# A change to a kernel

A Trainium2 kernel in raw Bass. Each change is traced through the code before it is run; then its result is given, and at the end why.

## The inputs

From the reference program:

~~~python
kernel_name = 'mk_vit_tower_cls_d1_tok_img1024_r4_055836'
~~~

The reference program's inputs, by name, type and shape:

~~~text
x: float32 [32, 3, 96, 96]
cls_tok: float32 [1, 1, 256]
L0_tok_cls_token: float32 [1, 1, 256]
L0_tok_cls_pos_embedding: float32 [1, 1, 256]
L0_tok_ln1_g: float32 [768]
L0_tok_ln1_b: float32 [768]
L0_tok_W: float32 [768, 256]
L0_tok_bias: float32 [256]
L0_tok_ln2_g: float32 [256]
L0_tok_ln2_b: float32 [256]
L0_attn_wq: float32 [256, 256]
L0_attn_bq: float32 [256]
L0_attn_wk: float32 [256, 256]
L0_attn_bk: float32 [256]
L0_attn_wv: float32 [256, 256]
L0_attn_bv: float32 [256]
L0_attn_wo: float32 [256, 256]
L0_attn_bo: float32 [256]
L0_attn_wfq: float32 [256, 256]
L0_attn_bfq: float32 [256]
L0_attn_wfg: float32 [256, 256]
L0_attn_bfg: float32 [256]
L0_attn_up: float32 [16, 1, 16]
L0_attn_uz: float32 [16, 1, 16]
L0_ffn_gate_w: float32 [256, 8]
L0_ffn_gate_b: float32 [8]
L0_ffn_expert_w: float32 [8, 256, 512]
L0_ffn_expert_b: float32 [8, 512]
L0_ffn_out_w: float32 [512, 256]
L0_ffn_out_b: float32 [256]
~~~

## The kernel

This version passes the check below. Parts that the changes do not touch are left out, as marked.

~~~python
import numpy as np
import concourse.bass as bass
from concourse import mybir
from concourse.alu_op_type import AluOpType as ALU
from contextlib import ExitStack
F32 = mybir.dt.float32
F32R = mybir.dt.float32r
U32 = mybir.dt.uint32
ACT = mybir.ActivationFunctionType
AX = mybir.AxisListType
BATCH, CH, IMG, PATCH = 32, 3, 96, 16
GRID = IMG // PATCH
DIM = 256
PDIM = CH * PATCH * PATCH
KC = DIM // 128
PC = PDIM // 128
SEQ = GRID * GRID + 2
HEADS, HD = 16, 16
HH = HEADS // 2
EXPERTS, HID = 8, 512
HC = HID // 128
IMGS = 3
TOK = IMGS * SEQ
TILES = -(-BATCH // IMGS)
EPS = 1e-5
PAIR = 2 * SEQ
HALF = HH * SEQ
ROOT2 = float(np.sqrt(2.0))
C_ID, C_PE, C_J, C_MASK, C_IOTA, C_SEL = 0, 128, 384, 992, 993, 1001
C_END = C_SEL + TOK
L_G1, L_B1, L_BQ, L_BK, L_BFQ, L_BFG, L_BV = 0, 6, 12, 14, 16, 18, 20
L_UPZ, L_GATE, L_EB = 22, 86, 102
L_END = L_EB + HC * EXPERTS
R_BIAS, R_G2, R_BO, R_OB, R_GB = 0, 256, 512, 768, 1024
R_END = 1032
def vit_tower(nc, x, w_patch, w_attn, w_exp, w_out, consts, cols, rows, heads4, out):
    es = ExitStack()
    with es:
        def sb(name, shape, dt=F32):
            return es.enter_context(nc.sbuf_tensor(name, shape, dt))
        def sem(name):
            return es.enter_context(nc.semaphore(name))
        cst = sb("cst", [128, C_END])
        col = sb("col", [128, L_END])
        row = sb("row", [TOK, R_END])
# ... lines 46 to 50 left out
        wa_hi = sb("wa_hi", [128, 6, KC, DIM], F32R)
        wa_lo = sb("wa_lo", [128, 6, KC, DIM], F32R)
        WQ, WK, WV, WFQ, WO, WFG = range(6)
# ... lines 54 to 57 left out
        fold_hi = sb("fold_hi", [128, EXPERTS, KC, DIM], F32R)
        fold_lo = sb("fold_lo", [128, EXPERTS, KC, DIM], F32R)
        fold_bias = sb("fold_bias", [EXPERTS, DIM])
        jmat = sb("jmat", [4 * HEADS, HEADS * SEQ], F32R)
        bias1 = sb("bias1", [TOK, DIM])
        extra = sb("extra", [TOK, DIM])
        bias_o = sb("bias_o", [TOK, DIM])
# ... lines 65 to 80 left out
        gamma2 = sb("gamma2", [TOK, DIM])
# ... lines 82 to 84 left out
        st3 = sb("st3", [TOK, 6])
        mv3 = sb("mv3", [TOK, 2])
        ve3 = sb("ve3", [TOK, 1])
        rs3 = sb("rs3", [TOK, 1])
        hn = sb("hn", [TOK, DIM])
        hT_hi = sb("hT_hi", [128, KC, TOK], F32R)
        hT_lo = sb("hT_lo", [128, KC, TOK], F32R)
        q = sb("q", [128, KC, TOK])
        q_hi = sb("q_hi", [128, KC, IMGS, TOK], F32R)
        q_lo = sb("q_lo", [128, KC, IMGS, TOK], F32R)
        k = sb("k", [128, KC, TOK])
        k_s = sb("k_s", [128, 2, KC, TOK], F32R)
        k_bd = sb("k_bd", [128, 2 * KC, HH, TOK], F32R)
        v_s = sb("v_s", [TOK, 2, HH, 2, HD])
        v_bd = sb("v_bd", [PAIR, IMGS, DIM])
        gsum = sb("gsum", [128, KC, IMGS])
        glo_hi = sb("glo_hi", [128, KC, IMGS], F32R)
        glo_lo = sb("glo_lo", [128, KC, IMGS], F32R)
        cth = sb("cth", [128, KC, TOK])
        epz = sb("epz", [TOK, 2 * HEADS])
        epz1 = sb("epz1", [TOK, HEADS])
        rp = sb("rp", [TOK, HEADS])
        sp = sb("sp", [TOK, 2 * HEADS])
        sp4 = sb("sp4", [TOK, 4 * HEADS], F32R)
        spT = sb("spT", [4 * HEADS, TOK], F32R)
        sq = sb("sq", [TOK, HEADS, SEQ])
# ... lines 111 to 125 left out
        un = sb("un", [TOK, DIM])
        uT_hi = sb("uT_hi", [128, KC, TOK], F32R)
        uT_lo = sb("uT_lo", [128, KC, TOK], F32R)
        logit = sb("logit", [TOK, EXPERTS])
        top = sb("top", [TOK, 8])
        topi = sb("topi", [TOK, 8], U32)
        topf = sb("topf", [TOK, 1])
        hot = sb("hot", [TOK, EXPERTS])
        hotT = sb("hotT", [EXPERTS, TOK])
        acc = sb("acc", [TOK, 2, DIM])
        biases = sb("biases", [TOK, DIM])
        res = sb("res", [TOK, DIM])
        bank = [es.enter_context(nc.psum_tensor(f"bank{i}", [128, 512], F32)) for i in range(8)]
        ident = cst[:, C_ID:C_ID + 128]
        idtok = cst[0:TOK, C_ID:C_ID + TOK]
# ... lines 141 to 146 left out
        ebT = col[:, L_EB:L_EB + HC * EXPERTS].rearrange("p (k n) -> p k n", k=HC)
        done = {name: sem("s_" + name) for name in """ld_cst ld_col ld_row ld_head4 ld_wp ld_wa ld_wout
            zeros nhalf bias_cols wp_hi wp_lo wa_hi wa_lo gate_hi gate_lo jmat
            mm_bias1 mm_bias_o mm_extra mm_fb bias1 bias_o extra gamma2 fold_bias
            mm_fold fold_hi fold_lo
            ld_x st1 mv1 ve1 rs1 xn mm_xT xT_hi xT_lo mm_y y st2 mv2 ve2 rs2 yg h h_res
            st3 mv3 ve3 rs3 hn mm_hT hT_hi hT_lo mm_q q q_hi q_lo mm_k k k_hi k_lo k_bd
            mm_v v_s v_bd gsum glo_hi glo_lo mm_c cth mm_pz epz epz1 rp sps spn sp_hi sp_lo mm_spT spT
            mm_g mm_s sq sc smax sd ex ssum rsum pr mm_pT pT mm_ctx ctx_hi ctx_lo mm_o h2
            st4 mv4 ve4 rs4 un mm_uT uT_hi uT_lo mm_lg logit top topi topf hot mm_f acc
            mm_hotT hotT mm_fbias biases res stored""".split()}
        ld_wexp = [sem(f"s_ld_wexp{n}") for n in range(2)]
        block = es.enter_context(nc.Block())
        def free(eng, semaphore, n):
            if not (isinstance(n, int) and n <= 0):
                eng.wait_ge(semaphore, n)
        def flat(t):
            return t.rearrange("p c t -> p (c t)")
        def diag(t, j):
            base = t[:, j, 0, 0:SEQ]
            return bass.AP(base.tensor, base.offset, [base.ap[0], [TOK + SEQ, IMGS], [1, SEQ]])
        def images(t, j):
            return t[:, j, :].rearrange("p (g t) -> p g t", g=IMGS)
        def wait_apart(eng, semaphore, n, settled):
            if not isinstance(n, int):
                eng.wait_ge(settled, 1)
            eng.wait_ge(semaphore, n)
        def has_next(i):
            return not (isinstance(i, int) and i >= TILES - 1)
        def run(eng, iteration):
            iteration(0, True, False, False)
            iteration(1, True, True, False)
            iteration(2, True, True, True)
            with eng.Fori(3, TILES - 2) as i:
                iteration(i, True, True, True)
            iteration(TILES - 2, True, True, True)
            iteration(TILES - 1, True, True, True)
            iteration(TILES, False, True, True)
            iteration(TILES + 1, False, False, True)
        @block.sync
        def _(sync):
            sync.dma_start(xt[:], x[0:TOK, :]).then_inc(done["ld_x"], 16)
            sync.dma_start(wp[:], w_patch).then_inc(done["ld_wp"], 16)
            sync.wait_ge(done["xn"], 1)
            sync.dma_start(xt[:], x[TOK:2 * TOK, :]).then_inc(done["ld_x"], 16)
            sync.dma_start(wa[:], w_attn).then_inc(done["ld_wa"], 16)
            def load_experts(n):
                if n >= 2:
                    sync.wait_ge(done["mm_fold"], 2 * n - 2)
                at = 2 * (n % 2)
                sync.dma_start(wexp[:, :, at:at + 2, :], w_exp[:, :, 2 * n:2 * n + 2, :]).then_inc(ld_wexp[n % 2], 16)
            load_experts(0)
            load_experts(1)
            def iteration(i, a, b, c):
                if a:
                    if isinstance(i, int) and i == 0:
                        load_experts(2)
                        load_experts(3)
                    if isinstance(i, int) and i == 0:
                        sync.wait_ge(done["zeros"], 4)
                    sync.wait_ge(done["k_lo"], i + 1)
                    free(sync, done["smax"], i)
                    for hd in range(HH):
                        part = slice(hd * HD, (hd + 1) * HD)
                        sync.dma_start(
                            k_bd[part, :, hd, :].bitcast(F32),
                            k_s[part].rearrange("p a k t -> p (a k) t").bitcast(F32)).then_inc(done["k_bd"], 16)
                    if not (isinstance(i, int) and i >= TILES - 2):
                        patches = x[bass.ds((i + 2) * TOK, TOK), :]
                        sync.wait_ge(done["xn"], i + 2)
                        sync.dma_start(xt[:], patches).then_inc(done["ld_x"], 16)
                    free(sync, done["mm_ctx"], i)
                    sync.wait_ge(done["v_s"], i + 1)
                    for g in range(IMGS):
                        for par in range(2):
                            sync.dma_start(v_bd[par * SEQ:(par + 1) * SEQ, g, :],
                                           v_s[g * SEQ:(g + 1) * SEQ, par].rearrange("p a b d -> p (a b d)"))\
                                .then_inc(done["v_bd"], 16)
                if c:
                    sync.wait_ge(done["res"], i - 1)
                    sync.dma_start(out[bass.ds((i - 2) * TOK, TOK), :], res[:]).then_inc(done["stored"], 16)
            run(sync, iteration)
            sync.wait_ge(done["stored"], 16 * TILES)
        @block.gpsimd
        def _(pool):
            pool.dma_start(cst[:], consts).then_inc(done["ld_cst"], 16)
            pool.memset(nhalf[:], -0.5).then_inc(done["nhalf"], 1)
            pool.memset(q_hi[:].bitcast(F32), 0.0).then_inc(done["zeros"], 1)
            pool.memset(q_lo[:].bitcast(F32), 0.0).then_inc(done["zeros"], 1)
            pool.memset(v_s[:], 0.0).then_inc(done["zeros"], 1)
            pool.memset(k_bd[:].bitcast(F32), 0.0).then_inc(done["zeros"], 1)
            pool.wait_ge(done["nhalf"], 1)
            def rstd(out_ap, in_ap, ready, result, n):
                pool.wait_ge(ready, n)
                pool.tensor_tensor(out_ap, in_ap, nhalf[:], ALU.pow).then_inc(result, 1)
            rstd(rs1[:], ve1[:], done["ve1"], done["rs1"], 1)
            def iteration(i, a, b, c):
                if a:
                    rstd(rs2[:], ve2[:], done["ve2"], done["rs2"], i + 1)
                    rstd(rs3[:], ve3[:], done["ve3"], done["rs3"], i + 1)
                if b:
                    pool.wait_ge(done["smax"], i)
                    pool.tensor_tensor(sd[:], sc[:], smax[:].unsqueeze(2).to_broadcast([TOK, HEADS, SEQ]),
                                       ALU.subtract).then_inc(done["sd"], 1)
                if b:
                    pool.wait_ge(done["rsum"], i)
                    free(pool, done["mm_pT"], 2 * (i - 1))
                    pool.tensor_tensor(pr[:], ex[:], rsum[:].unsqueeze(2).to_broadcast([TOK, HEADS, SEQ]),
                                       ALU.mult).then_inc(done["pr"], 1)
                if a:
                    pool.wait_ge(done["q_hi"], i + 1)
                    for j in range(KC):
                        pool.tensor_tensor(diag(q_lo, j), images(q, j), diag(q_hi, j).bitcast(F32),
                                           ALU.subtract).then_inc(done["q_lo"], 1)
                    if has_next(i):
                        rstd(rs1[:], ve1[:], done["ve1"], done["rs1"], i + 2)
                if b:
                    rstd(rs4[:], ve4[:], done["ve4"], done["rs4"], i)
                if a:
                    if isinstance(i, int) and i == 0:
                        pool.wait_ge(done["bias_o"], 1)
                    pool.wait_ge(done["h"], i + 1)
                    free(pool, done["h2"], i)
                    pool.tensor_tensor(h_res[:], h[:], bias_o[:], ALU.add).then_inc(done["h_res"], 1)
            run(pool, iteration)
        @block.scalar
        def _(act):
            act.dma_start(col[:], cols).then_inc(done["ld_col"], 16)
# ... lines 275 to 288 left out
            def fold_hi_part(e0, e1):
                for e in range(e0, e1):
                    act.wait_ge(done["mm_fold"], e + 1)
                    act.copy(fold_hi[:, e].rearrange("p k d -> p (k d)"), bank[2 + e % 2][:, :]).then_inc(done["fold_hi"], 1)
            def patches_hi(n, tile):
                act.wait_ge(done["mm_xT"], 2 * tile + n + 1)
                if n == 0:
                    free(act, done["mm_y"], tile)
                act.copy(flat(xT_hi[:, 3 * n:3 * n + 3, :]), bank[n][:, 0:3 * TOK]).then_inc(done["xT_hi"], 1)
            def iteration(i, a, b, c):
                first = isinstance(i, int) and i == 0
                def exponentials():
                    act.wait_ge(done["sd"], i)
                    free(act, done["pr"], i - 1)
                    act.activation(ex[:], sd[:], ACT.Exp).then_inc(done["ex"], 1)
# ... lines 304 to 332 left out
                    free(act, done["mm_fbias"], i - 2)
                    act.copy(hotT[:], bank[7][0:EXPERTS, 0:TOK]).then_inc(done["hotT"], 1)
                if a:
                    act.wait_ge(done["mm_q"], i + 1)
                    if first:
                        act.wait_ge(done["bias_cols"], 2)
                        act.wait_ge(done["zeros"], 4)
                    for m in range(KC):
                        ins = act.activation(q[:, m, :], bank[0][:, m * TOK:(m + 1) * TOK], ACT.Identity,
                                             bias=col[:, L_BQ + m:L_BQ + m + 1])
                    ins.then_inc(done["q"], 1)
                    act.wait_ge(done["q"], i + 1)
                    for m in range(KC):
                        ins = act.copy(diag(q_hi, m), images(q, m))
                    ins.then_inc(done["q_hi"], 1)
                if c:
                    act.wait_ge(done["mm_fbias"], i - 1)
                    free(act, done["res"], i - 2)
                    act.copy(biases[:], bank[6][0:TOK, 0:DIM]).then_inc(done["biases"], 1)
                if a:
                    act.wait_ge(done["mm_k"], i + 1)
                    for m in range(KC):
                        ins = act.activation(k[:, m, :], bank[1][:, m * TOK:(m + 1) * TOK], ACT.Identity,
                                             bias=bk4[:, m:m + 1], scale=0.25)
                    ins.then_inc(done["k"], 1)
                    act.wait_ge(done["k"], i + 1)
                    free(act, done["k_bd"], 16 * HH * i)
                    act.copy(k_s[:, 0], k[:]).then_inc(done["k_hi"], 1)
                    act.wait_ge(done["mm_v"], i + 1)
                    free(act, done["v_bd"], 6 * 16 * i)
                    pv = bank[0][0:TOK, 0:DIM].rearrange("p (a b d) -> p a b d", a=HH, b=2)
                    for par in range(2):
                        ins = act.copy(v_s[:, par, :, par, :], pv[:, :, par, :])
                    ins.then_inc(done["v_s"], 1)
                if b:
                    for n in range(2):
                        act.wait_ge(done["mm_pT"], 2 * (i - 1) + n + 1)
                        if n == 0:
                            free(act, done["mm_ctx"], i - 1)
                        act.copy(flat(pT[:, n * HH // 2:(n + 1) * HH // 2, :]), bank[6 + n][0:PAIR, 0:HH // 2 * TOK])\
                            .then_inc(done["pT"], 1)
                if a:
                    act.wait_ge(done["mm_c"], i + 1)
                    for m in range(KC):
                        ins = act.activation(cth[:, m, :], bank[1][:, m * TOK:(m + 1) * TOK], ACT.Tanh, bias=bf[:, m:m + 1])
                    ins.then_inc(done["cth"], 1)
                if b:
# ... lines 380 to 390 left out
        def _(pe):
            def mm3(o, left, right):
                last = len(left) - 1
                for n, ((lh, ll), (rh, rl)) in enumerate(zip(left, right)):
                    pe.matmul(o, lh, rh, start=(n == 0), stop=False)
                    pe.matmul(o, lh, rl, start=False, stop=False)
                    ins = pe.matmul(o, ll, rh, start=False, stop=(n == last))
                return ins
# ... lines 399 to 417 left out
            def fold(e0, e1):
                for e in range(e0, e1):
                    pe.wait_ge(ld_wexp[e // 2 % 2], 16 * (e // 4 + 1))
                    if e >= 2:
                        pe.wait_ge(done["fold_lo"], e - 1)
                    for m in range(KC):
                        for j in range(HC):
                            ins = pe.matmul(bank[2 + e % 2][:, m * DIM:(m + 1) * DIM],
                                            wexp[:, j, e % 4, m * 128:(m + 1) * 128], wout[:, j, :],
                                            start=(j == 0), stop=(j == HC - 1))
                    ins.then_inc(done["mm_fold"], 1)
            def transpose_patches(n, tile):
                pe.wait_ge(done["xn"], tile + 1)
                for j in range(3):
                    ins = pe.transpose(bank[n][:, j * TOK:(j + 1) * TOK],
                                       xn[:, (3 * n + j) * 128:(3 * n + j + 1) * 128], idtok)
                ins.then_inc(done["mm_xT"], 1)
            def iteration(i, a, b, c):
                first = isinstance(i, int) and i == 0
                hT = [(hT_hi[:, j, :], hT_lo[:, j, :]) for j in range(KC)]
                uT = [(uT_hi[:, j, :], uT_lo[:, j, :]) for j in range(KC)]
                def weights(which, m):
                    return [tuple(w[:, which, j, m * 128:(m + 1) * 128] for w in (wa_hi, wa_lo)) for j in range(KC)]
                def project(bk, which, result):
                    for m in range(KC):
                        ins = mm3(bank[bk][:, m * TOK:(m + 1) * TOK], weights(which, m), hT)
                    ins.then_inc(result, 1)
                def experts(n):
                    for e in (2 * n, 2 * n + 1):
                        ins = mm3(bank[2 + n % 2][0:TOK, (e % 2) * DIM:(e % 2 + 1) * DIM], uT,
                                  [(fold_hi[:, e, j, :], fold_lo[:, e, j, :]) for j in range(KC)])
                    ins.then_inc(done["mm_f"], 1)
# ... lines 450 to 462 left out
                    pe.transpose(bank[7][0:4 * HEADS, 0:TOK], sp4[:].bitcast(F32), idtok).then_inc(done["mm_spT"], 1)
                if c:
                    pe.wait_ge(done["un"], i - 1)
                    for j in range(KC):
                        ins = pe.transpose(bank[2][:, j * TOK:(j + 1) * TOK], un[:, j * 128:(j + 1) * 128], idtok)
                    ins.then_inc(done["mm_uT"], 1)
                if b:
                    pe.wait_ge(done["spT"], i)
                    for n in range(2):
                        pe.matmul(bank[6 + n][0:TOK, 0:HALF], spT[:], jmat[:, n * HALF:(n + 1) * HALF],
                                  start=True, stop=True).then_inc(done["mm_g"], 1)
                    pe.wait_ge(done["k_bd"], 16 * HH * i)
                    free(pe, done["h2"], i - 1)
                    for n in range(2):
                        o = bank[4 + n][0:TOK, 0:HALF].rearrange("p (a b) -> p a b", a=HH)
                        keys = [tuple(k_bd[:, KC * w + n, :, g * SEQ:(g + 1) * SEQ] for w in range(2))
                                for g in range(IMGS)]
                        mm3(o, [(q_hi[:, n, g, :], q_lo[:, n, g, :]) for g in range(IMGS)],
                            keys).then_inc(done["mm_s"], 1)
                if c:
                    pe.wait_ge(done["uT_lo"], i - 1)
                    free(pe, done["acc"], EXPERTS * (i - 2))
                    if isinstance(i, int) and i == 2:
                        pe.wait_ge(done["fold_lo"], EXPERTS)
                    mm3(bank[3][0:TOK, 0:EXPERTS], uT,
                        [(gate_hi[:, j, :], gate_lo[:, j, :]) for j in range(KC)]).then_inc(done["mm_lg"], 1)
                    experts(0)
                if isinstance(i, int) and i < 2:
                    fold(4 * i, 4 * i + 4)
                if a:
                    pe.wait_ge(done["hn"], i + 1)
                    for j in range(KC):
                        ins = pe.transpose(bank[0][:, j * TOK:(j + 1) * TOK], hn[:, j * 128:(j + 1) * 128], idtok)
                    ins.then_inc(done["mm_hT"], 1)
                if c:
                    pe.wait_ge(done["logit"], i - 1)
                    experts(1)
                    pe.wait_ge(done["hot"], i - 1)
                    pe.transpose(bank[7][0:EXPERTS, 0:TOK], hot[:], idtok).then_inc(done["mm_hotT"], 1)
                if a:
                    if first:
                        pe.wait_ge(done["wa_lo"], 6)
                    pe.wait_ge(done["hT_lo"], i + 1)
                    project(0, WQ, done["mm_q"])
                if c:
                    pe.wait_ge(done["hotT"], i - 1)
                    pe.matmul(bank[6][0:TOK, 0:DIM], hotT[:], fold_bias[:], start=True, stop=True)\
                        .then_inc(done["mm_fbias"], 1)
                if a:
                    project(1, WK, done["mm_k"])
                    pe.wait_ge(done["q"], i + 1)
                    mm3(bank[0][0:TOK, 0:DIM], hT, [(wa_hi[:, WV, j, :], wa_lo[:, WV, j, :]) for j in range(KC)])\
                        .then_inc(done["mm_v"], 1)
                if b:
                    if c:
                        pe.wait_ge(done["biases"], i - 1)
                    pe.wait_ge(done["pr"], i)
# ... lines 520 to 522 left out
                            ins = pe.transpose(bank[6 + n][0:PAIR, j * TOK:(j + 1) * TOK], pair, idtok)
                        ins.then_inc(done["mm_pT"], 1)
                if a:
                    pe.wait_ge(done["k"], i + 1)
                    pe.wait_ge(done["q_lo"], KC * (i + 1))
                    pe.wait_ge(done["glo_lo"], i + 1)
                    both = [tuple(diag(t, j) for t in (q_hi, q_lo)) for j in range(KC)] + \
                        [tuple(t[:, j, :].unsqueeze(2).to_broadcast([128, IMGS, SEQ]) for t in (glo_hi, glo_lo))
                         for j in range(KC)]
                    for m in range(KC):
                        o = bank[1][:, m * TOK:(m + 1) * TOK].rearrange("p (g t) -> p g t", g=IMGS)
                        ins = mm3(o, weights(WFQ, m) + weights(WFG, m), both)
                    ins.then_inc(done["mm_c"], 1)
                if b:
                    pe.wait_ge(done["pT"], 2 * i)
                    pe.wait_ge(done["v_bd"], 6 * 16 * i)
# ... lines 539 to 544 left out
                                            pT[:, j, g * SEQ:(g + 1) * SEQ], start=True, stop=True)
                    ins.then_inc(done["mm_ctx"], 1)
                if a:
                    if has_next(i):
                        pe.wait_ge(done["v_s"], i + 1)
                        transpose_patches(0, i + 1)
                    pe.wait_ge(done["cth"], i + 1)
                    for j in range(KC):
# ... lines 553 to 570 left out
        def _(dve):
            def stats(in_ap, st, s_st, mv, s_mv, ve, s_ve, n):
                dve.bn_stats(st, in_ap).then_inc(s_st, 1)
                wait_apart(dve, s_st, n, done["ve1"])
                dve.bn_aggr(mv[:], st).then_inc(s_mv, 1)
                dve.wait_ge(s_mv, n)
                dve.tensor_scalar(ve[:], mv[:, 1:2], EPS, None, ALU.add).then_inc(s_ve, 1)
            def normalise(o, in_ap, mv, rs, s_rs, n, result):
                dve.wait_ge(s_rs, n)
                dve.tensor_scalar(o, in_ap, mv[:, 0:1], rs[:], ALU.subtract, ALU.mult).then_inc(result, 1)
            def ln1(n):
                dve.wait_ge(done["ld_x"], 16 * n)
                for c in range(2):
                    ins = dve.bn_stats(st1[:, c, :], xt[:, c * 384:(c + 1) * 384])
                ins.then_inc(done["st1"], 1)
                wait_apart(dve, done["st1"], n, done["ve1"])
                dve.bn_aggr(mv1[:], st1[:].rearrange("p a b -> p (a b)")).then_inc(done["mv1"], 1)
                dve.wait_ge(done["mv1"], n)
                dve.tensor_scalar(ve1[:], mv1[:, 1:2], EPS, None, ALU.add).then_inc(done["ve1"], 1)
# ... lines 590 to 605 left out
            dve.tensor_tensor(extra[:], bank[6][0:TOK, 0:DIM], pe_pos, ALU.add).then_inc(done["extra"], 1)
            dve.tensor_scalar(gamma2[:], row[:, R_G2:R_G2 + DIM], patch_mask, None, ALU.mult).then_inc(done["gamma2"], 1)
# ... lines 608 to 618 left out
                dve.wait_ge(done["mm_fb"], 1)
                dve.tensor_tensor(fold_bias[:], bank[7][0:EXPERTS, 0:DIM], row[0:EXPERTS, R_OB:R_OB + DIM], ALU.add)\
                    .then_inc(done["fold_bias"], 1)
            def fold_lo_part(e0, e1):
                for e in range(e0, e1):
                    dve.wait_ge(done["fold_hi"], e + 1)
                    o, hi = (t[:, e].rearrange("p k d -> p (k d)") for t in (fold_lo, fold_hi))
                    dve.tensor_tensor(o, bank[2 + e % 2][:, :], hi.bitcast(F32), ALU.subtract).then_inc(done["fold_lo"], 1)
            def split_lo(t_lo, t_hi, psum, s_hi, n, result):
                dve.wait_ge(s_hi, n)
                dve.tensor_tensor(t_lo, psum, t_hi.bitcast(F32), ALU.subtract).then_inc(result, 1)
            def patches_lo(n, tile):
                split_lo(flat(xT_lo[:, 3 * n:3 * n + 3, :]), flat(xT_hi[:, 3 * n:3 * n + 3, :]),
                         bank[n][:, 0:3 * TOK], done["xT_hi"], 2 * tile + n + 1, done["xT_lo"])
            def iteration(i, a, b, c):
                first = isinstance(i, int) and i == 0
                def experts(n):
                    dve.wait_ge(done["mm_f"], 4 * (i - 2) + n + 1)
                    for e in (2 * n, 2 * n + 1):
                        psum = bank[2 + n % 2][0:TOK, (e % 2) * DIM:(e % 2 + 1) * DIM]
                        which = 1 if e in (3, 5, 7) else 0
                        before = acc[:, which, :]
                        if e == 0:
                            before = h2[:]
                        elif e == 3:
                            dve.wait_ge(done["biases"], i - 1)
                            before = biases[:]
                        else:
                            dve.wait_ge(done["acc"], EXPERTS * (i - 2) + (e if e <= 2 else e - 1))
                        dve.scalar_tensor_tensor(acc[:, which, :], psum, hot[:, e:e + 1], before,
                                                 ALU.mult, ALU.add).then_inc(done["acc"], 1)
                def scores(n):
                    dve.wait_ge(done["mm_s"], 2 * (i - 1) + n + 1)
                    dve.wait_ge(done["sq"], 2 * (i - 1) + n + 1)
                    dve.tensor_tensor(flat(sc[:, n * HH:(n + 1) * HH, :]), bank[4 + n][0:TOK, 0:HALF],
                                      flat(sq[:, n * HH:(n + 1) * HH, :]), ALU.subtract).then_inc(done["sc"], 1)
# ... lines 655 to 688 left out
                    fold_lo_part(4 * i, 4 * i + 4)
                if c:
                    dve.wait_ge(done["mm_lg"], i - 1)
                    dve.tensor_tensor(logit[:], bank[3][0:TOK, 0:EXPERTS], row[:, R_GB:R_GB + EXPERTS], ALU.add)\
                        .then_inc(done["logit"], 1)
                    wait_apart(dve, done["logit"], i - 1, done["ve1"])
                    dve.max(top[:], logit[:]).then_inc(done["top"], 1)
# ... lines 696 to 717 left out
                if c:
                    experts(1)
                if a:
                    dve.wait_ge(done["gsum"], i + 1)
                    dve.tensor_scalar(glo_hi[:], gsum[:], 1.0 / SEQ, None, ALU.mult).then_inc(done["glo_hi"], 1)
                    dve.wait_ge(done["glo_hi"], i + 1)
                    dve.scalar_tensor_tensor(glo_lo[:], gsum[:], 1.0 / SEQ, glo_hi[:].bitcast(F32),
                                             ALU.mult, ALU.subtract).then_inc(done["glo_lo"], 1)
                    dve.wait_ge(done["k_hi"], i + 1)
                    dve.tensor_tensor(k_s[:, 1], k[:], k_s[:, 0].bitcast(F32), ALU.subtract).then_inc(done["k_lo"], 1)
# ... lines 728 to 743 left out
                    dve.tensor_scalar(epz1[:], epz[:, HEADS:2 * HEADS], 1.0, None, ALU.add).then_inc(done["epz1"], 1)
                    dve.tensor_scalar(sp[:, 0:HEADS], epz[:, 0:HEADS], 1.0, ROOT2 / SEQ, ALU.add, ALU.mult)\
                        .then_inc(done["sps"], 1)
                if b:
                    dve.wait_ge(done["h2"], i)
                    stats(h2[:], st4[:], done["st4"], mv4, done["mv4"], ve4, done["ve4"], i)
                if a:
# ... lines 751 to 753 left out
                    dve.wait_ge(done["rp"], i + 1)
                    dve.scalar_tensor_tensor(sp[:, HEADS:2 * HEADS], sp[:, 0:HEADS], -float(SEQ), rp[:],
                                             ALU.mult, ALU.mult).then_inc(done["spn"], 1)
                if a and has_next(i):
                    patches_lo(1, i + 1)
                if a:
                    dve.wait_ge(done["spn"], i + 1)
                    dve.tensor_copy(sp4[:, 0:2 * HEADS], sp[:]).then_inc(done["sp_hi"], 1)
# ... lines 762 to 765 left out
                    normalise(un[:], h2[:], mv4, rs4, done["rs4"], i, done["un"])
                if c:
                    experts(3)
                    dve.wait_ge(done["acc"], EXPERTS * (i - 1))
                    free(dve, done["stored"], 16 * (i - 2))
                    dve.tensor_tensor(res[:], acc[:, 0, :], acc[:, 1, :], ALU.add).then_inc(done["res"], 1)
            run(dve, iteration)
def _constants():
    c = np.zeros((128, C_END), np.float32)
    c[:, C_ID:C_ID + 128] = np.eye(128)
    omega = np.arange(DIM // 4, dtype=np.float32) / np.float32(DIM // 4 - 1)
    omega = (np.float32(1.0) / np.float32(10000.0) ** omega).astype(np.float32)
    yy, xx = np.meshgrid(np.arange(GRID), np.arange(GRID), indexing="ij")
    yo = yy.reshape(-1)[:, None].astype(np.float32) * omega[None]
    xo = xx.reshape(-1)[:, None].astype(np.float32) * omega[None]
    pe = np.concatenate((np.sin(xo), np.cos(xo), np.sin(yo), np.cos(yo)), axis=1)
    for g in range(IMGS):
        c[g * SEQ + 2:(g + 1) * SEQ, C_PE:C_PE + DIM] = pe
        c[g * SEQ + 2:(g + 1) * SEQ, C_MASK] = 1.0
        c[0, C_SEL + g * SEQ + 2:C_SEL + (g + 1) * SEQ] = 1.0
        c[1, C_SEL + g * SEQ] = 1.0
        c[2:4, C_SEL + g * SEQ + 1] = 1.0
    for hd in range(HEADS):
        at = slice(C_J + hd * SEQ, C_J + (hd + 1) * SEQ)
        for part in range(2):
            c[2 * HEADS * part + hd, at] = np.arange(SEQ)
            c[2 * HEADS * part + HEADS + hd, at] = 1.0
    c[:, C_IOTA:C_IOTA + EXPERTS] = np.arange(EXPERTS)
    return c
def kernel(**inputs):
# ... lines 796 to 802 left out
    def chunks(w):
        return w.reshape(-1, 128, *w.shape[1:]).swapaxes(0, 1)
    def patch_order(w):
        return w.reshape(PATCH * PATCH, CH, *w.shape[1:]).swapaxes(0, 1).reshape(PDIM, *w.shape[1:])
# ... lines 807 to 831 left out
    args = [nc.dram_tensor(k, v.shape, F32, kind="ExternalInput").ap() for k, v in arrays.items()]
    args.append(nc.dram_tensor("out", (TILES * TOK, DIM), F32, kind="ExternalOutput").ap())
# ... lines 834 to 837 left out
~~~

## The check

Each version is built for the chip and then run in the instruction-level simulator with its race detector on. The run must end, and the outputs must be finite and agree with the reference within bounds. A version can fail by a data race, a semaphore race, a deadlock, NaN or inf, wrong values, a read of memory that it has not written, or a refusal by the build. The simulator fills memory that was never written with NaN and refuses most reads of bytes that still belong to an earlier tile.

## Change 1, to the kernel above

~~~diff
--- before.py
+++ after.py
@@ -58,6 +58,8 @@
         fold_hi = sb("fold_hi", [128, EXPERTS, KC, DIM], F32R)
         fold_lo = sb("fold_lo", [128, EXPERTS, KC, DIM], F32R)
         fold_bias = sb("fold_bias", [EXPERTS, DIM])
+        fbias_hi = sb("fbias_hi", [EXPERTS, DIM], F32R)
+        fbias_lo = sb("fbias_lo", [EXPERTS, DIM], F32R)
         jmat = sb("jmat", [4 * HEADS, HEADS * SEQ], F32R)
         bias1 = sb("bias1", [TOK, DIM])
         extra = sb("extra", [TOK, DIM])
@@ -89,17 +91,20 @@
         hn = sb("hn", [TOK, DIM])
         hT_hi = sb("hT_hi", [128, KC, TOK], F32R)
         hT_lo = sb("hT_lo", [128, KC, TOK], F32R)
+        qk = sb("qk", [TOK, 2, DIM])
         q = sb("q", [128, KC, TOK])
-        q_hi = sb("q_hi", [128, KC, IMGS, TOK], F32R)
-        q_lo = sb("q_lo", [128, KC, IMGS, TOK], F32R)
+        q_hi = sb("q_hi", [128, KC, TOK], F32R)
+        q_lo = sb("q_lo", [128, KC, TOK], F32R)
+        q_bd = sb("q_bd", [128, 2 * KC, IMGS, TOK], F32R)
         k = sb("k", [128, KC, TOK])
         k_s = sb("k_s", [128, 2, KC, TOK], F32R)
         k_bd = sb("k_bd", [128, 2 * KC, HH, TOK], F32R)
         v_s = sb("v_s", [TOK, 2, HH, 2, HD])
         v_bd = sb("v_bd", [PAIR, IMGS, DIM])
         gsum = sb("gsum", [128, KC, IMGS])
-        glo_hi = sb("glo_hi", [128, KC, IMGS], F32R)
-        glo_lo = sb("glo_lo", [128, KC, IMGS], F32R)
+        glo_hi = sb("glo_hi", [128, KC, IMGS, SEQ], F32R)
+        glo_lo = sb("glo_lo", [128, KC, IMGS, SEQ], F32R)
+        craw = sb("craw", [TOK, DIM])
         cth = sb("cth", [128, KC, TOK])
         epz = sb("epz", [TOK, 2 * HEADS])
         epz1 = sb("epz1", [TOK, HEADS])
@@ -131,7 +136,7 @@
         topi = sb("topi", [TOK, 8], U32)
         topf = sb("topf", [TOK, 1])
         hot = sb("hot", [TOK, EXPERTS])
-        hotT = sb("hotT", [EXPERTS, TOK])
+        hotT = sb("hotT", [EXPERTS, TOK], F32R)
         acc = sb("acc", [TOK, 2, DIM])
         biases = sb("biases", [TOK, DIM])
         res = sb("res", [TOK, DIM])
@@ -147,11 +152,11 @@
         ebT = col[:, L_EB:L_EB + HC * EXPERTS].rearrange("p (k n) -> p k n", k=HC)
         done = {name: sem("s_" + name) for name in """ld_cst ld_col ld_row ld_head4 ld_wp ld_wa ld_wout
             zeros nhalf bias_cols wp_hi wp_lo wa_hi wa_lo gate_hi gate_lo jmat
-            mm_bias1 mm_bias_o mm_extra mm_fb bias1 bias_o extra gamma2 fold_bias
+            mm_bias1 mm_bias_o mm_extra mm_fb bias1 bias_o extra gamma2 fold_bias fbias_hi fbias_lo
             mm_fold fold_hi fold_lo
             ld_x st1 mv1 ve1 rs1 xn mm_xT xT_hi xT_lo mm_y y st2 mv2 ve2 rs2 yg h h_res
-            st3 mv3 ve3 rs3 hn mm_hT hT_hi hT_lo mm_q q q_hi q_lo mm_k k k_hi k_lo k_bd
-            mm_v v_s v_bd gsum glo_hi glo_lo mm_c cth mm_pz epz epz1 rp sps spn sp_hi sp_lo mm_spT spT
+            st3 mv3 ve3 rs3 hn mm_hT hT_hi hT_lo mm_qk qt kt q q_hi q_lo q_bd mm_k k k_hi k_lo k_bd
+            mm_v v_s v_bd gsum glo_hi glo_lo mm_c craw mm_cT cth mm_pz epz epz1 rp sps spn sp_hi sp_lo mm_spT spT
             mm_g mm_s sq sc smax sd ex ssum rsum pr mm_pT pT mm_ctx ctx_hi ctx_lo mm_o h2
             st4 mv4 ve4 rs4 un mm_uT uT_hi uT_lo mm_lg logit top topi topf hot mm_f acc
             mm_hotT hotT mm_fbias biases res stored""".split()}
@@ -167,6 +172,8 @@
             return bass.AP(base.tensor, base.offset, [base.ap[0], [TOK + SEQ, IMGS], [1, SEQ]])
         def images(t, j):
             return t[:, j, :].rearrange("p (g t) -> p g t", g=IMGS)
+        def means():
+            return gsum[:].rearrange("p k g -> p (k g)").unsqueeze(2).to_broadcast([128, KC * IMGS, SEQ])
         def wait_apart(eng, semaphore, n, settled):
             if not isinstance(n, int):
                 eng.wait_ge(settled, 1)
@@ -203,7 +210,7 @@
                         load_experts(2)
                         load_experts(3)
                     if isinstance(i, int) and i == 0:
-                        sync.wait_ge(done["zeros"], 4)
+                        sync.wait_ge(done["zeros"], 3)
                     sync.wait_ge(done["k_lo"], i + 1)
                     free(sync, done["smax"], i)
                     for hd in range(HH):
@@ -231,8 +238,7 @@
         def _(pool):
             pool.dma_start(cst[:], consts).then_inc(done["ld_cst"], 16)
             pool.memset(nhalf[:], -0.5).then_inc(done["nhalf"], 1)
-            pool.memset(q_hi[:].bitcast(F32), 0.0).then_inc(done["zeros"], 1)
-            pool.memset(q_lo[:].bitcast(F32), 0.0).then_inc(done["zeros"], 1)
+            pool.memset(q_bd[:].bitcast(F32), 0.0).then_inc(done["zeros"], 1)
             pool.memset(v_s[:], 0.0).then_inc(done["zeros"], 1)
             pool.memset(k_bd[:].bitcast(F32), 0.0).then_inc(done["zeros"], 1)
             pool.wait_ge(done["nhalf"], 1)
@@ -255,9 +261,7 @@
                                        ALU.mult).then_inc(done["pr"], 1)
                 if a:
                     pool.wait_ge(done["q_hi"], i + 1)
-                    for j in range(KC):
-                        pool.tensor_tensor(diag(q_lo, j), images(q, j), diag(q_hi, j).bitcast(F32),
-                                           ALU.subtract).then_inc(done["q_lo"], 1)
+                    pool.tensor_tensor(q_lo[:], q[:], q_hi[:].bitcast(F32), ALU.subtract).then_inc(done["q_lo"], 1)
                     if has_next(i):
                         rstd(rs1[:], ve1[:], done["ve1"], done["rs1"], i + 2)
                 if b:
@@ -268,6 +272,10 @@
                     pool.wait_ge(done["h"], i + 1)
                     free(pool, done["h2"], i)
                     pool.tensor_tensor(h_res[:], h[:], bias_o[:], ALU.add).then_inc(done["h_res"], 1)
+                if c:
+                    pool.wait_ge(done["acc"], EXPERTS * (i - 1))
+                    free(pool, done["stored"], 16 * (i - 2))
+                    pool.tensor_tensor(res[:], acc[:, 0, :], acc[:, 1, :], ALU.add).then_inc(done["res"], 1)
             run(pool, iteration)
         @block.scalar
         def _(act):
@@ -333,37 +341,40 @@
                     free(act, done["mm_fbias"], i - 2)
                     act.copy(hotT[:], bank[7][0:EXPERTS, 0:TOK]).then_inc(done["hotT"], 1)
                 if a:
-                    act.wait_ge(done["mm_q"], i + 1)
+                    act.wait_ge(done["mm_qk"], i + 1)
+                    for which, result in ((0, "qt"), (1, "kt")):
+                        act.copy(qk[:, which], bank[1][0:TOK, which * DIM:(which + 1) * DIM]).then_inc(done[result], 1)
+                if c:
+                    act.wait_ge(done["mm_fbias"], i - 1)
+                    free(act, done["res"], i - 2)
+                    act.copy(biases[:], bank[6][0:TOK, 0:DIM]).then_inc(done["biases"], 1)
+                if a:
                     if first:
                         act.wait_ge(done["bias_cols"], 2)
-                        act.wait_ge(done["zeros"], 4)
+                        act.wait_ge(done["zeros"], 3)
+                    act.wait_ge(done["mm_k"], i + 1)
                     for m in range(KC):
-                        ins = act.activation(q[:, m, :], bank[0][:, m * TOK:(m + 1) * TOK], ACT.Identity,
+                        ins = act.activation(q[:, m, :], bank[1][:, m * TOK:(m + 1) * TOK], ACT.Identity,
                                              bias=col[:, L_BQ + m:L_BQ + m + 1])
                     ins.then_inc(done["q"], 1)
                     act.wait_ge(done["q"], i + 1)
+                    act.copy(q_hi[:], q[:]).then_inc(done["q_hi"], 1)
                     for m in range(KC):
-                        ins = act.copy(diag(q_hi, m), images(q, m))
-                    ins.then_inc(done["q_hi"], 1)
-                if c:
-                    act.wait_ge(done["mm_fbias"], i - 1)
-                    free(act, done["res"], i - 2)
-                    act.copy(biases[:], bank[6][0:TOK, 0:DIM]).then_inc(done["biases"], 1)
-                if a:
-                    act.wait_ge(done["mm_k"], i + 1)
-                    for m in range(KC):
-                        ins = act.activation(k[:, m, :], bank[1][:, m * TOK:(m + 1) * TOK], ACT.Identity,
+                        ins = act.activation(k[:, m, :], bank[1][:, (KC + m) * TOK:(KC + m + 1) * TOK], ACT.Identity,
                                              bias=bk4[:, m:m + 1], scale=0.25)
                     ins.then_inc(done["k"], 1)
-                    act.wait_ge(done["k"], i + 1)
-                    free(act, done["k_bd"], 16 * HH * i)
-                    act.copy(k_s[:, 0], k[:]).then_inc(done["k_hi"], 1)
+                    act.wait_ge(done["gsum"], i + 1)
+                    act.activation(glo_hi[:].rearrange("p k g t -> p (k g) t"), means(), ACT.Copy, scale=1.0 / SEQ)\
+                        .then_inc(done["glo_hi"], 1)
                     act.wait_ge(done["mm_v"], i + 1)
                     free(act, done["v_bd"], 6 * 16 * i)
                     pv = bank[0][0:TOK, 0:DIM].rearrange("p (a b d) -> p a b d", a=HH, b=2)
                     for par in range(2):
                         ins = act.copy(v_s[:, par, :, par, :], pv[:, :, par, :])
                     ins.then_inc(done["v_s"], 1)
+                    act.wait_ge(done["k"], i + 1)
+                    free(act, done["k_bd"], 16 * HH * i)
+                    act.copy(k_s[:, 0], k[:]).then_inc(done["k_hi"], 1)
                 if b:
                     for n in range(2):
                         act.wait_ge(done["mm_pT"], 2 * (i - 1) + n + 1)
@@ -373,6 +384,12 @@
                             .then_inc(done["pT"], 1)
                 if a:
                     act.wait_ge(done["mm_c"], i + 1)
+                    act.copy(craw[:], bank[0][0:TOK, 0:DIM]).then_inc(done["craw"], 1)
+                    for part, t in enumerate((q_hi, q_lo)):
+                        for j in range(KC):
+                            ins = act.copy(diag(q_bd, KC * part + j), images(t.bitcast(F32), j))
+                    ins.then_inc(done["q_bd"], 1)
+                    act.wait_ge(done["mm_cT"], i + 1)
                     for m in range(KC):
                         ins = act.activation(cth[:, m, :], bank[1][:, m * TOK:(m + 1) * TOK], ACT.Tanh, bias=bf[:, m:m + 1])
                     ins.then_inc(done["cth"], 1)
@@ -436,12 +453,11 @@
                 first = isinstance(i, int) and i == 0
                 hT = [(hT_hi[:, j, :], hT_lo[:, j, :]) for j in range(KC)]
                 uT = [(uT_hi[:, j, :], uT_lo[:, j, :]) for j in range(KC)]
-                def weights(which, m):
-                    return [tuple(w[:, which, j, m * 128:(m + 1) * 128] for w in (wa_hi, wa_lo)) for j in range(KC)]
-                def project(bk, which, result):
-                    for m in range(KC):
-                        ins = mm3(bank[bk][:, m * TOK:(m + 1) * TOK], weights(which, m), hT)
-                    ins.then_inc(result, 1)
+                def transpose(o, tokens, result):
+                    for j in range(KC):
+                        ins = pe.transpose(o[:, j * TOK:(j + 1) * TOK], tokens[:, j * 128:(j + 1) * 128], idtok)
+                    if result:
+                        ins.then_inc(result, 1)
                 def experts(n):
                     for e in (2 * n, 2 * n + 1):
                         ins = mm3(bank[2 + n % 2][0:TOK, (e % 2) * DIM:(e % 2 + 1) * DIM], uT,
@@ -463,39 +479,36 @@
                     pe.transpose(bank[7][0:4 * HEADS, 0:TOK], sp4[:].bitcast(F32), idtok).then_inc(done["mm_spT"], 1)
                 if c:
                     pe.wait_ge(done["un"], i - 1)
-                    for j in range(KC):
-                        ins = pe.transpose(bank[2][:, j * TOK:(j + 1) * TOK], un[:, j * 128:(j + 1) * 128], idtok)
-                    ins.then_inc(done["mm_uT"], 1)
+                    transpose(bank[2], un, done["mm_uT"])
                 if b:
                     pe.wait_ge(done["spT"], i)
                     for n in range(2):
                         pe.matmul(bank[6 + n][0:TOK, 0:HALF], spT[:], jmat[:, n * HALF:(n + 1) * HALF],
                                   start=True, stop=True).then_inc(done["mm_g"], 1)
+                    pe.wait_ge(done["q_bd"], i)
                     pe.wait_ge(done["k_bd"], 16 * HH * i)
                     free(pe, done["h2"], i - 1)
                     for n in range(2):
                         o = bank[4 + n][0:TOK, 0:HALF].rearrange("p (a b) -> p a b", a=HH)
                         keys = [tuple(k_bd[:, KC * w + n, :, g * SEQ:(g + 1) * SEQ] for w in range(2))
                                 for g in range(IMGS)]
-                        mm3(o, [(q_hi[:, n, g, :], q_lo[:, n, g, :]) for g in range(IMGS)],
+                        mm3(o, [(q_bd[:, n, g, :], q_bd[:, KC + n, g, :]) for g in range(IMGS)],
                             keys).then_inc(done["mm_s"], 1)
                 if c:
                     pe.wait_ge(done["uT_lo"], i - 1)
-                    free(pe, done["acc"], EXPERTS * (i - 2))
+                    pe.wait_ge(done["sq"], 2 * (i - 1) if b else 2 * TILES)
                     if isinstance(i, int) and i == 2:
                         pe.wait_ge(done["fold_lo"], EXPERTS)
-                    mm3(bank[3][0:TOK, 0:EXPERTS], uT,
+                    mm3(bank[7][0:TOK, DIM:DIM + EXPERTS], uT,
                         [(gate_hi[:, j, :], gate_lo[:, j, :]) for j in range(KC)]).then_inc(done["mm_lg"], 1)
                     experts(0)
                 if isinstance(i, int) and i < 2:
                     fold(4 * i, 4 * i + 4)
                 if a:
                     pe.wait_ge(done["hn"], i + 1)
-                    for j in range(KC):
-                        ins = pe.transpose(bank[0][:, j * TOK:(j + 1) * TOK], hn[:, j * 128:(j + 1) * 128], idtok)
-                    ins.then_inc(done["mm_hT"], 1)
-                if c:
-                    pe.wait_ge(done["logit"], i - 1)
+                    transpose(bank[0], hn, done["mm_hT"])
+                if c:
+                    free(pe, done["acc"], EXPERTS * (i - 2))
                     experts(1)
                     pe.wait_ge(done["hot"], i - 1)
                     pe.transpose(bank[7][0:EXPERTS, 0:TOK], hot[:], idtok).then_inc(done["mm_hotT"], 1)
@@ -503,16 +516,20 @@
                     if first:
                         pe.wait_ge(done["wa_lo"], 6)
                     pe.wait_ge(done["hT_lo"], i + 1)
-                    project(0, WQ, done["mm_q"])
+                    mm3(bank[1][0:TOK, 0:2 * DIM].rearrange("p (w d) -> p w d", w=2), hT,
+                        [(wa_hi[:, WQ:WK + 1, j, :], wa_lo[:, WQ:WK + 1, j, :]) for j in range(KC)])\
+                        .then_inc(done["mm_qk"], 1)
                 if c:
                     pe.wait_ge(done["hotT"], i - 1)
-                    pe.matmul(bank[6][0:TOK, 0:DIM], hotT[:], fold_bias[:], start=True, stop=True)\
+                    pe.matmul(bank[6][0:TOK, 0:DIM], hotT[:], fbias_hi[:], start=True, stop=False)
+                    pe.matmul(bank[6][0:TOK, 0:DIM], hotT[:], fbias_lo[:], start=False, stop=True)\
                         .then_inc(done["mm_fbias"], 1)
                 if a:
-                    project(1, WK, done["mm_k"])
-                    pe.wait_ge(done["q"], i + 1)
                     mm3(bank[0][0:TOK, 0:DIM], hT, [(wa_hi[:, WV, j, :], wa_lo[:, WV, j, :]) for j in range(KC)])\
                         .then_inc(done["mm_v"], 1)
+                    pe.wait_ge(done["kt"], i + 1)
+                    transpose(bank[1], qk[:, 0], None)
+                    transpose(bank[1][:, KC * TOK:], qk[:, 1], done["mm_k"])
                 if b:
                     if c:
                         pe.wait_ge(done["biases"], i - 1)
@@ -523,16 +540,13 @@
                             ins = pe.transpose(bank[6 + n][0:PAIR, j * TOK:(j + 1) * TOK], pair, idtok)
                         ins.then_inc(done["mm_pT"], 1)
                 if a:
-                    pe.wait_ge(done["k"], i + 1)
-                    pe.wait_ge(done["q_lo"], KC * (i + 1))
+                    pe.wait_ge(done["v_s"], i + 1)
+                    pe.wait_ge(done["q_lo"], i + 1)
                     pe.wait_ge(done["glo_lo"], i + 1)
-                    both = [tuple(diag(t, j) for t in (q_hi, q_lo)) for j in range(KC)] + \
-                        [tuple(t[:, j, :].unsqueeze(2).to_broadcast([128, IMGS, SEQ]) for t in (glo_hi, glo_lo))
-                         for j in range(KC)]
-                    for m in range(KC):
-                        o = bank[1][:, m * TOK:(m + 1) * TOK].rearrange("p (g t) -> p g t", g=IMGS)
-                        ins = mm3(o, weights(WFQ, m) + weights(WFG, m), both)
-                    ins.then_inc(done["mm_c"], 1)
+                    mm3(bank[0][0:TOK, 0:DIM], [(q_hi[:, j, :], q_lo[:, j, :]) for j in range(KC)] +
+                        [tuple(t[:, j].rearrange("p g t -> p (g t)") for t in (glo_hi, glo_lo)) for j in range(KC)],
+                        [(wa_hi[:, which, j, :], wa_lo[:, which, j, :]) for which in (WFQ, WFG) for j in range(KC)])\
+                        .then_inc(done["mm_c"], 1)
                 if b:
                     pe.wait_ge(done["pT"], 2 * i)
                     pe.wait_ge(done["v_bd"], 6 * 16 * i)
@@ -545,8 +559,10 @@
                                             pT[:, j, g * SEQ:(g + 1) * SEQ], start=True, stop=True)
                     ins.then_inc(done["mm_ctx"], 1)
                 if a:
+                    pe.wait_ge(done["k"], i + 1)
+                    pe.wait_ge(done["craw"], i + 1)
+                    transpose(bank[1], craw, done["mm_cT"])
                     if has_next(i):
-                        pe.wait_ge(done["v_s"], i + 1)
                         transpose_patches(0, i + 1)
                     pe.wait_ge(done["cth"], i + 1)
                     for j in range(KC):
@@ -619,6 +635,11 @@
                 dve.wait_ge(done["mm_fb"], 1)
                 dve.tensor_tensor(fold_bias[:], bank[7][0:EXPERTS, 0:DIM], row[0:EXPERTS, R_OB:R_OB + DIM], ALU.add)\
                     .then_inc(done["fold_bias"], 1)
+                dve.wait_ge(done["fold_bias"], 1)
+                dve.tensor_copy(fbias_hi[:], fold_bias[:]).then_inc(done["fbias_hi"], 1)
+                dve.wait_ge(done["fbias_hi"], 1)
+                dve.tensor_tensor(fbias_lo[:], fold_bias[:], fbias_hi[:].bitcast(F32), ALU.subtract)\
+                    .then_inc(done["fbias_lo"], 1)
             def fold_lo_part(e0, e1):
                 for e in range(e0, e1):
                     dve.wait_ge(done["fold_hi"], e + 1)
@@ -689,7 +710,7 @@
                     fold_lo_part(4 * i, 4 * i + 4)
                 if c:
                     dve.wait_ge(done["mm_lg"], i - 1)
-                    dve.tensor_tensor(logit[:], bank[3][0:TOK, 0:EXPERTS], row[:, R_GB:R_GB + EXPERTS], ALU.add)\
+                    dve.tensor_tensor(logit[:], bank[7][0:TOK, DIM:DIM + EXPERTS], row[:, R_GB:R_GB + EXPERTS], ALU.add)\
                         .then_inc(done["logit"], 1)
                     wait_apart(dve, done["logit"], i - 1, done["ve1"])
                     dve.max(top[:], logit[:]).then_inc(done["top"], 1)
@@ -718,10 +739,9 @@
                 if c:
                     experts(1)
                 if a:
-                    dve.wait_ge(done["gsum"], i + 1)
-                    dve.tensor_scalar(glo_hi[:], gsum[:], 1.0 / SEQ, None, ALU.mult).then_inc(done["glo_hi"], 1)
                     dve.wait_ge(done["glo_hi"], i + 1)
-                    dve.scalar_tensor_tensor(glo_lo[:], gsum[:], 1.0 / SEQ, glo_hi[:].bitcast(F32),
+                    dve.scalar_tensor_tensor(glo_lo[:].rearrange("p k g t -> p (k g) t"), means(), 1.0 / SEQ,
+                                             glo_hi[:].rearrange("p k g t -> p (k g) t").bitcast(F32),
                                              ALU.mult, ALU.subtract).then_inc(done["glo_lo"], 1)
                     dve.wait_ge(done["k_hi"], i + 1)
                     dve.tensor_tensor(k_s[:, 1], k[:], k_s[:, 0].bitcast(F32), ALU.subtract).then_inc(done["k_lo"], 1)
@@ -744,6 +764,8 @@
                     dve.tensor_scalar(epz1[:], epz[:, HEADS:2 * HEADS], 1.0, None, ALU.add).then_inc(done["epz1"], 1)
                     dve.tensor_scalar(sp[:, 0:HEADS], epz[:, 0:HEADS], 1.0, ROOT2 / SEQ, ALU.add, ALU.mult)\
                         .then_inc(done["sps"], 1)
+                if a and has_next(i):
+                    patches_lo(1, i + 1)
                 if b:
                     dve.wait_ge(done["h2"], i)
                     stats(h2[:], st4[:], done["st4"], mv4, done["mv4"], ve4, done["ve4"], i)
@@ -754,8 +776,6 @@
                     dve.wait_ge(done["rp"], i + 1)
                     dve.scalar_tensor_tensor(sp[:, HEADS:2 * HEADS], sp[:, 0:HEADS], -float(SEQ), rp[:],
                                              ALU.mult, ALU.mult).then_inc(done["spn"], 1)
-                if a and has_next(i):
-                    patches_lo(1, i + 1)
                 if a:
                     dve.wait_ge(done["spn"], i + 1)
                     dve.tensor_copy(sp4[:, 0:2 * HEADS], sp[:]).then_inc(done["sp_hi"], 1)
@@ -766,9 +786,6 @@
                     normalise(un[:], h2[:], mv4, rs4, done["rs4"], i, done["un"])
                 if c:
                     experts(3)
-                    dve.wait_ge(done["acc"], EXPERTS * (i - 1))
-                    free(dve, done["stored"], 16 * (i - 2))
-                    dve.tensor_tensor(res[:], acc[:, 0, :], acc[:, 1, :], ALU.add).then_inc(done["res"], 1)
             run(dve, iteration)
 def _constants():
     c = np.zeros((128, C_END), np.float32)
~~~

### Trace

1. Hunks, in order. The sizes are SEQ=38, TOK=114, IMGS=3, TILES=11 and HALF=304.
- New buffers: `fbias_hi/lo`, `qk`, `q_bd`, `craw`. `q_hi/q_lo` become dense, `glo_hi/lo` gain a SEQ dimension, and `hotT` becomes F32R.
- `zeros` counts 3 memsets instead of 4.
- Pool: dense `q_lo`; `res` moves here from the vector engine.
- Scalar: token-major `qk` copies from bank 1, `q`/`k` from bank 1, `glo_hi`, later `k_hi`, `craw`, `q_bd`.
- PE: `mm_qk`, `mm_k` and `mm_cT` in bank 1; `mm_v` and `mm_c` in bank 0; `mm_lg` moves from bank 3 to bank 7 columns 256:264 behind a new `sq` wait; the `acc` wait moves to before `experts(1)`; bias matmul in two halves.
- Vector: `fbias` split, `logit` from bank 7, broadcast `glo_lo`, `patches_lo(1)` earlier, `res` removed.

2. Is `zeros` consistent? Three memsets remain (`q_bd`, `v_s`, `k_bd`), and both sync and scalar wait for 3. The counts agree.

3. Bank 1 in tile i. `mm_qk` writes `bank[1][0:TOK, 0:2*DIM]`, 512 fp32 columns, exactly one 2 KiB bank. The moving operand `wa_hi[:, WQ:WK+1, j, :]` has 2×256=512 columns, which is legal. Scalar copies the two halves, incrementing `qt` and then `kt`. PE waits for `kt` at i+1 before the transposes overwrite the bank. ScalarE is strict FIFO, so the `qt` copy precedes `kt`. The transposes fill columns 0:456, and the last increments `mm_k`. Scalar reads 0:228 for q and 228:456 for k. `transpose(bank[1], craw, done["mm_cT"])` waits for `k`, issued after `q`. The scale 0.25 and the bias columns still apply per feature.

4. Bank 0. hT transposes are read by the hT splits, then `hT_lo` is awaited before `mm_qk` and the following `mm_v`. `mm_c` waits for `v_s` at i+1, and `transpose_patches(0, i+1)` comes after the `craw` wait. Each overwrite has its reader's semaphore ahead of it.

5. Does `q_bd` meet its readers and sources? Scalar writes it after `mm_c` reaches i+1. `mm_c` waited for `q_lo` at i+1, so pool's result exists. The previous reader, `mm_s` in iteration i, was issued on PE before `mm_c`; matmuls complete in program order. The next reader waits `done["q_bd"], i` in the next iteration. The `diag` index reaches 3 of the 4 planes, so it is in bounds.

6. `glo_hi`: input `means()` is [128,6,38], and so is the output view. The old values were read by `mm_c` of the preceding tile, which scalar has already awaited. `glo_lo` waits for `glo_hi`. `k_hi` now sits behind `v_s`, but `mm_v` does not need `k_hi` or `k_lo`, so no cycle appears. The line computing `gsum` is left out.

7. `fbias_lo` is written by vector long before `hot`. PE's bias matmul waits for `hotT`, which follows `mm_hotT`, which follows `hot`. That chain orders it. Both matmul operands are now F32R.

8. Bank 7 within iteration i, with b and c true. PE issues `mm_g` for n=1 into `bank[7][0:TOK, 0:304]`. Then `mm_s` goes to banks 4 and 5, then `mm_lg` goes to `bank[7][0:TOK, 256:264]`. These columns lie inside the `mm_g` result. Who has read that result before `mm_lg` starts?
The consumer signals `sq`. Vector's `scores(n)` waits `done["sq"], 2*(i-1)+n+1`, so this iteration's two reads raise it to 2i-1 and 2i. The new wait is `pe.wait_ge(done["sq"], 2 * (i - 1) if b else 2 * TILES)`.
At i=2, `mm_g` n=1 is read when `sq` goes from 3 to 4, yet PE asks for 2, already reached in iteration 1. At i=5 it asks for 8 while the reads give 9 and 10. At i=11 it asks for 20 while they give 21 and 22. At i=12 b is false and 22 is right, but there `2*(i-1)` would also be 22. The wait is one tile short in every iteration where `mm_g` runs.

9. Does another wait cover it? Between `mm_g` and `mm_lg`, PE waits for `q_bd` at i (end of the previous scalar iteration), `k_bd` at 128·i, `h2` at i-1 and `uT_lo` at i-1, and at i=2 also for `fold_lo` at 8, counted in iteration 1. The first three concern tile i-1's preparation or the tile before it. `uT_lo` depends on `mm_uT`, issued before `mm_g`, so that chain can finish without the `sq` read. Only an engine order placing `sq` ahead of the uT split would close it, and those scalar and vector lines are left out. `mm_uT` being issued before `mm_g` suggests the split comes first.

10. Consequence: `mm_lg` writes columns 256:264 of bank 7 while the `sq` producer may be reading 0:304 on the same partitions. The Trainium skill's PSUM page says TensorE and another engine on one bank and quadrant at once raise `PSUM_COLLISION`. Columns 256:264 would also put logits into the last head's scores.

11. `res` on pool reads `acc`. Who holds back vector's next `e == 0` write of `acc[:, 0]`? That write waits for `mm_f`, and PE waits only for the vector's own `acc` count. `biases` waits for `res`, but is needed only at e=3. In iteration 12 pool has neither an a nor a b step, so no printed line orders its iteration-11 `res` read before vector's write for the last tile. The vector lines around `experts(0)` are left out. This is a second possible race, met later.

12. Weighing: buffers, shapes and the q/k/c rearrangement close. The short `sq` wait is met first, at i=2, with both accesses overlapping in bank 7 and no printed ordering. The `acc` read in the drain is second. The forecast is a data race on bank 7 between `mm_lg` and the read behind `sq`; the remaining doubt is the unseen order of `sq` against the uT split.

Verdict before the run: it fails with a data race (chance of passing: 9 in 100).

### Result

The version failed with a data race.

~~~text
PsumBankConflict: PSUM bank conflict (core 0): PE WRITE(bank7) and the earlier Activation READ(bank7) both use PSUM bank 7, partitions 0-31, and nothing orders them: the earlier instruction is Activation instruction #83 and engine PE is only synchronized with Activation instructions through #81.
Prior Instruction I-512 : ACT Activation wait:S[s_mm_g]>=4 out=[dt.float32@sq_set+304:[[608, 114], [1, 304]]] in=[dt.float32@bank7_set:[[512, 114], [1, 304]], 0, 1, 0] func=ActivationFunctionType.Square  update:S[s_sq]++1
Current Instruction I-1189 :  PE Matmult wait:S[s_fold_lo]>=8 out=[dt.float32@bank7_set+256:[[512, 114], [1, 8]]] in=[dt.float32r@gate_hi_set:[[16, 128], [1, 8]], dt.float32r@uT_hi_set:[[228, 128], [1, 114]]] start_tensor_calc=True stop_tensor_calc=False tile_size=(128, 128) tile_position=(0, 0) 
~~~

## Trying a fix

Step 8 found this fault. I-1189 is the `mm_lg` write to columns 256:264 of bank 7. I-512 is the `sq` read that waited for `s_mm_g` at 4, the last of iteration 2. PE must wait for `2 * i`. A wait is also added for the doubt of step 11 about the `acc` write.

~~~diff
--- before.py
+++ after.py
@@ -497,5 +497,5 @@
                 if c:
                     pe.wait_ge(done["uT_lo"], i - 1)
-                    pe.wait_ge(done["sq"], 2 * (i - 1) if b else 2 * TILES)
+                    pe.wait_ge(done["sq"], 2 * i if b else 2 * TILES)
                     if isinstance(i, int) and i == 2:
                         pe.wait_ge(done["fold_lo"], EXPERTS)
@@ -661,4 +661,5 @@
                         before = acc[:, which, :]
                         if e == 0:
+                            free(dve, done["res"], i - 2)
                             before = h2[:]
                         elif e == 3:
~~~

At i=2 PE now asks `sq` for 4, the count that I-512 raises, and at i=12 the total stays 22. The vector engine asks `res` for i-2, the sum over the preceding tile, before it overwrites `acc[:, 0]`. Pool reaches that sum without needing the new write. The risk is a deadlock if left-out scalar lines put the `sq` reads behind something that needs `mm_lg`, or a further fault in the moved waits. Passing is the likelier end. Chance of passing: 77 in 100.

The patched version passed the check.

The run confirms that waiting for `2 * i` removes the reported race and that no deadlock follows; the patched version was not run on a chip. It cures that fault and keeps the change. PE gives up the overlap of `mm_lg`, and of `experts(0)` behind it, with the `sq` reads. The `res` wait before `e == 0` was not tested alone, so its need is not proven; left-out vector lines may already give that order.

## Why change 1 failed

The new wait before `mm_lg` asked `sq` for `2 * (i - 1)`, a count already reached in the preceding iteration, so PE could write bank 7 while Activation still read this iteration's `mm_g` result there. A count taken as proof that a bank is free must include the last read that comes before the write, since PE and Activation may not use one PSUM bank and quadrant unordered. Before the change `mm_lg` wrote bank 3, and the next printed PE write to bank 7 after `mm_g` was `mm_hotT`, behind the `hot` wait.

A chip could be harmed: the Trainium skill's page "PSUM — Partial Sum Buffer" says that colliding reads mostly return wrong data.

The trace in hindsight. The forecast was right, and step 8 decided it.

Step 8 is false in "in every iteration where `mm_g` runs": at i=1 `mm_g` runs but c is False, so the wait is not issued; it is short from i=2 to i=11.

Step 10 is false in "the last head's scores": bank 7 holds heads 8 to 15 at 38 columns each, so columns 256 to 263 belong to head 14 (228 to 265), and they feed `sq`.

Step 9 left open, over left-out lines, whether the uT split precedes `sq`; the message bears out that PE's waits do not cover the bank 7 read.

Step 11 is false in "PE waits only for the vector's own `acc` count": the `mm_f` that the `e == 0` write needs comes from `experts(0)`, whose printed waits include `uT_lo` and `sq`, and the `acc` wait now stands behind it, before `experts(1)`. None of these waits names `res`, so the doubt itself stays. Step 11's doubt about `acc` also rested on left-out lines. No run reported that race: the first one stopped at bank 7, and the patched version has a wait for it.

To carry over. When a matmul output moves into a PSUM bank that another result already uses in the same iteration, compute the count that the reader's semaphore reaches after the last read of that bank that must come before the new write. Check that the new wait asks for that count rather than the previous tile's, or that another wait already orders the read before the write.
